# A change to a kernel

A Trainium2 kernel in raw Bass. Each change is traced through the code before it is run; then its result is given, and at the end why.

## The inputs

The reference program's inputs, by name, type and shape:

~~~text
x: float32 [64, 32, 256]
ctx_512: float32 [64, 257, 64]
L0_xattn_Wq: float32 [256, 256]
L0_xattn_Wkv_expand: float32 [512, 64]
L0_xattn_Wout: float32 [256, 256]
L0_attn_g_norm: float32 [256]
L0_attn_Wq: float32 [256, 2048]
L0_attn_Wkv: float32 [256, 256]
L0_attn_Wout: float32 [2048, 256]
L0_attn_g_out: float32 [256]
L0_ffn_Wr: float32 [16, 256]
L0_ffn_br: float32 [16]
L0_ffn_W1: float32 [1024, 256]
L0_ffn_W2: float32 [256, 1024]
L1_xattn_Wq: float32 [2048, 256]
L1_xattn_w_kc_q: float32 [16, 128, 192]
L1_xattn_w_kc_kv: float32 [16, 128, 64]
L1_xattn_W_qr: float32 [16, 192, 64]
L1_xattn_W_kr: float32 [16, 64, 64]
L1_xattn_Wo: float32 [256, 2048]
L1_attn_Wq: float32 [16, 256, 16]
L1_attn_bq: float32 [16, 16]
L1_attn_Wk: float32 [4, 256, 16]
L1_attn_bk: float32 [4, 16]
L1_attn_Wv: float32 [4, 256, 16]
L1_attn_bv: float32 [4, 16]
L1_ffn_router_w: float32 [256, 8]
L1_ffn_gate_w: float32 [8, 256, 512]
L1_ffn_up_w: float32 [8, 256, 512]
L1_ffn_down_w: float32 [8, 512, 256]
~~~

## The kernel

This version passes the check below. Parts that the changes do not touch are left out, as marked.

~~~python
import concourse.bass as bass
from concourse import mybir
from contextlib import ExitStack
F32 = mybir.dt.float32
BF16 = mybir.dt.bfloat16
I32 = mybir.dt.int32
U32 = mybir.dt.uint32
ALU = mybir.AluOpType
ACT = mybir.ActivationFunctionType
X_AXIS = mybir.AxisListType.X
P = 128
BATCH, SEQ, DIM = 64, 32, 256
KEYS, CTX = 257, 64
TOKENS = BATCH * SEQ
TILES = TOKENS // P
TB = P // SEQ
KC = DIM // P
HEADS = 16
HD = DIM // HEADS
GROUPS = 4
PER = HEADS // GROUPS
DH = 128
LN_EPS = 1e-5
MASKED = -1e30
C_IDENT = 0
C_QMASK = 128
C_RMASK = 132
C_CAUSAL = 136
# ... lines 29 to 42 left out
class Link:
    def __init__(self, engine, semaphore, per):
        self.engine, self.semaphore, self.per = engine, semaphore, per
    def tile(self, t):
        self.base, self.made = t * self.per, 0
    def __call__(self, instruction):
        self.made += 1
        assert self.made <= self.per
        instruction.then_inc(self.semaphore, 1)
        self.engine.wait_ge(self.semaphore, self.base + self.made)
    def end(self):
        assert self.made == self.per, (self.made, self.per)
def run_steps(engine, step, first, last, full_from, full_to, unroll=2, tiles=TILES):
# ... lines 56 to 67 left out
class Moments:
# ... lines 69 to 79 left out
    def roots(self, engine, semaphore, eps, scale=1.0):
        link = Link(engine, semaphore, Root.LINKS + 5)
# ... lines 82 to 86 left out
        link(self.nc.vector.tensor_scalar(self.work[:, 0:TILES], self.moments[:, :, 1], scale, eps, ALU.mult, ALU.add))
        self.factors = self.root(link)
        link.end()
    def apply(self, t, x, out):
        return self.nc.vector.tensor_scalar(out, x, row(self.moments, t)[:, 0:1], self.factors[:, bass.ds(t, 1)],
                                            ALU.subtract, ALU.mult)
class RowNorm:
# ... lines 94 to 102 left out
    def __call__(self, link, x, out):
# ... lines 104 to 109 left out
        return nc.vector.tensor_scalar(out, x, self.moments[:, 0:1], rstd, ALU.subtract, ALU.mult)
class Root:
# ... lines 112 to 117 left out
    def __call__(self, link):
        v = self.nc.vector
        link(v.tensor_scalar(self.guess.bitcast(I32), self.v.bitcast(I32), 1, None, ALU.logical_shift_right))
        link(v.tensor_scalar(self.y0.bitcast(I32), self.guess.bitcast(I32), -1.0, float(self.MAGIC), ALU.mult, ALU.add))
        for y, three, out in ((self.y0, 3.0, self.y1), (self.y1, 12.0, self.y2)):
            self.square(link, y)
            link(v.scalar_tensor_tensor(out=out, in0=self.a, scalar=three, in1=y, op0=ALU.subtract, op1=ALU.mult))
        self.square(link, self.y2)
        link(v.tensor_scalar(self.b, self.a, -0.5 / 16 ** 3, 1.5 / 16, ALU.mult, ALU.add))
        link(v.tensor_tensor(self.y3, self.y2, self.b, ALU.mult))
        return self.y3
    def square(self, link, y):
        v = self.nc.vector
        if self.n == 1:
            link(v.scalar_tensor_tensor(out=self.a, in0=y, scalar=self.v, in1=y, op0=ALU.mult, op1=ALU.mult))
        else:
            link(v.tensor_tensor(self.b, y, self.v, ALU.mult))
            link(v.tensor_tensor(self.a, self.b, y, ALU.mult))
def wait_count(engine, semaphore, count):
    if not isinstance(count, int) or count > 0:
        engine.wait_ge(semaphore, count)
def small_attention(nc, name, scope, moments, x_sb, consts, ident, ident16, causal16, loaded, cross, w, ctx32=None, beside=None, background=None):
    sb, pb, sem = scope(name)
    kin = CTX if cross else P
    kchunks = 1 if cross else KC
# ... lines 143 to 151 stand in the diff
    probsT = sb("probsT", [P, HEADS * SEQ])
    top = sb("top", [P, HEADS])
    total = sb("total", [P, HEADS])
    inverse = sb("inverse", [P, HEADS])
    oT = sb("oT", [P, KC, P])
# ... lines 157 to 169 stand in the diff
        @block.tensor
        def _(pe):
            for s, n in loaded:
                pe.wait_ge(s, n)
            def turn(t):
                pe.wait_ge(xn_ready, t + 1)
                for c in range(KC):
                    last = nc.tensor.transpose(ps_T[:, c * P:(c + 1) * P], xn[:, c * P:(c + 1) * P], ident)
                last.then_inc(turned, 1)
            def keys_queries(t):
                pe.wait_ge(xnT_ready, t + 1)
                for m in range(KC):
                    for c in range(kchunks):
                        nc.tensor.matmul(ps_k[:, m * P:(m + 1) * P], w["k"][:, c, m * P:(m + 1) * P],
                                         srcT[:, c, :, 0, :], start=(c == 0), stop=(c == kchunks - 1))
                for m in range(KC):
                    for c in range(KC):
                        last = nc.tensor.matmul(ps_q[:, m * P:(m + 1) * P], w["q"][:, c, m * P:(m + 1) * P],
                                                xnT[:, c, :], start=(c == 0), stop=(c == KC - 1))
                last.then_inc(qk_made, 1)
            def values(t, half):
                wait_count(pe, v_ready, 2 * t + half)
                for n in range(2):
                    b = 2 * half + n
                    for c in range(kchunks):
# ... lines 195 to 221 stand in the diff
                    half = slice(64 * p, 64 * p + 64)
                    for b in range(TB):
                        at = ((p * KC + m) * TB + b) * SEQ
                        last = nc.tensor.matmul(ps_o[half, m * P + b * SEQ:m * P + (b + 1) * SEQ],
                                                v_blocks[u][:, b * GROUPS + g, :, :].rearrange("p h d -> p (h d)"),
                                                probsT[:, at:at + SEQ], start=True, stop=True)
                last.then_inc(o_made, 1)
            def finish(t):
                pe.wait_ge(oT_ready, t + 1)
                for c in range(KC):
                    if cross:
                        last = nc.tensor.matmul(ps_out[:, 0:DIM], oT[:, c, :], w["o"][:, c, :], start=(c == 0), stop=(c == KC - 1))
                    else:
                        last = nc.tensor.transpose(ps_out[:, c * P:(c + 1) * P], oT[:, c, :], ident)
# ... lines 236 to 260 stand in the diff
        if beside:
            block.gpsimd(beside)
        @block.scalar
        def _(act):
            def turned_out(t):
                act.wait_ge(turned, t + 1)
                wait_count(act, v_made, 2 * t)
                last = nc.scalar.copy(xnT[:, :, :], ps_T.rearrange("p (c t) -> p c t", c=KC))
                if cross:
                    last = nc.scalar.copy(srcT[:, 0, :, :, :], ctx32[:, bass.ds(t, 1), :].rearrange("p a (b k) -> p (a b) k", b=TB)
                                          .unsqueeze(2).to_broadcast([CTX, TB, 4, SEQ]))
                else:
                    for c in range(KC):
# ... lines 274 to 286 stand in the diff
                if half == 0:
                    wait_count(act, o_made, t - 1)
                for r in range(PER):
                    src = ps_v[:, :].rearrange("p (b n) -> p b n", b=2)[:, :, 0:vw]
                    if cross:
                        src = src.rearrange("p b (g r d) -> p b g r d", g=GROUPS, r=PER)[:, :, :, r, :]
                    else:
                        src = src.rearrange("p b (g d) -> p b g d", g=GROUPS)
# ... lines 295 to 300 stand in the diff
                if cross:
                    nc.scalar.copy(oT[:, :, :], o_view).then_inc(oT_ready, 1)
                else:
                    for m in range(KC):
                        last = nc.scalar.activation(oT[:, m, :], o_view[:, m, :], ACT.Identity, bias=w["bv"][:, m:m + 1])
                    last.then_inc(oT_ready, 1)
            def exponentials(t):
                act.wait_ge(shifted_ready, t + 1)
                nc.scalar.activation(exps[:, :, :], shifted[:, :, :], ACT.Exp).then_inc(exps_ready, 1)
# ... lines 310 to 317 stand in the diff
                    values_out(i + 1, 1 - u, 0)
# ... lines 319 to 334 stand in the diff
                    mask = consts[:, C_QMASK:C_QMASK + PER]
# ... lines 336 to 386 stand in the diff
    out_norm = RowNorm(nc, sb, "out_norm", consts, EPS_LN)
    xn = sb("xn", [P, DIM])
    xnT = [sb(f"xnT{u}", [P, KC, P]) for u in range(2)]
    xn4T = sb("xn4T", [P, KC, TB, 4, SEQ])
    qT = sb("qT", [P, GROUPS, TB, PER, SEQ])
    qT_squared = sb("qT_squared", [P, GROUPS, TB, PER, SEQ])
    k_squared = sb("k_squared", [P, DH])
    k_work = sb("k_work", [P, 8])
    k_sum = sb("k_sum", [P, 1])
    k_root = Root(nc, k_work)
    k_norm = sb("k_norm", [P, DH])
    kT = [sb(f"kT{u}", [P, P]) for u in range(2)]
    v4 = [sb(f"v4{u}", [P, TB, DH]) for u in range(2)]
    q_work = sb("q_work", [P, 8 * HEADS])
    q_root = Root(nc, q_work, HEADS)
    scaled = sb("scaled", [P, HEADS, SEQ])
    exps = sb("exps", [P, HEADS, SEQ])
    probs = sb("probs", [P, HEADS * SEQ])
    probsT = sb("probsT", [P, GROUPS, TB, SEQ])
    total = sb("total", [P, HEADS])
    inverse = sb("inverse", [P, HEADS])
    oT = sb("oT", [P, PER, GROUPS, P])
    out_normed = sb("out_normed", [P, DIM])
    out_scaled = sb("out_scaled", [P, DIM])
    ps_T, ps_k, ps_v = pb("ps_T"), pb("ps_k"), pb("ps_v")
    ps_q = [pb("ps_q0"), pb("ps_q1")]
    ps_scores, ps_o, ps_out = pb("ps_scores"), pb("ps_o"), pb("ps_out")
    ps_norms = ps_T[:, DIM:DIM + HEADS]
    ps_kT = ps_k[:, DH:DH + P]
    names = ("xn_ready turned xnT_ready k_made k_sum_ready k_normed k_turned kT_ready v_made v_ready q_made q_ready "
             "squares_ready scores_made scaled_ready exps_ready probs_ready o_made oT_ready out_made x_ready "
             "dve_roots dve_k dve_q dve_tail dve_out").split()
    s = {n: sem(n) for n in names}
    with nc.Block() as block:
        @block.tensor
        def _(pe):
            for semaphore, n in loaded:
                pe.wait_ge(semaphore, n)
            def queries(t, u, g):
                if g == 0:
                    pe.wait_ge(s["xnT_ready"], t + 1)
                wait_count(pe, s["q_ready"], 4 * t + g - 1)
                for h in range(PER):
                    head = PER * g + h
                    for c in range(KC):
                        last = nc.tensor.matmul(ps_q[g % 2][:, h * P:(h + 1) * P], wq[:, c, head * DH:(head + 1) * DH],
                                                xnT[u][:, c, :], start=(c == 0), stop=(c == KC - 1))
                last.then_inc(s["q_made"], 1)
            def turn(t):
                pe.wait_ge(s["xn_ready"], t + 1)
                wait_count(pe, s["scaled_ready"], t - 1)
                for c in range(KC):
                    last = nc.tensor.transpose(ps_T[:, c * P:(c + 1) * P], xn[:, c * P:(c + 1) * P], ident)
                last.then_inc(s["turned"], 1)
# ... lines 441 to 446 left out
            def turn_keys(t):
                pe.wait_ge(s["k_normed"], t + 1)
                nc.tensor.transpose(ps_kT, k_norm[:, :], ident).then_inc(s["k_turned"], 1)
# ... lines 450 to 456 left out
            def scores(t, u, g, more):
                if g == 0:
                    pe.wait_ge(s["kT_ready"], t + 1)
                    wait_count(pe, s["scaled_ready"], t)
                    if more:
                        pe.wait_ge(s["xnT_ready"], t + 2)
                pe.wait_ge(s["squares_ready"], 4 * t + g + 1)
                for b in range(TB):
                    at = g * TB + b
                    nc.tensor.matmul(ps_scores[:, at * SEQ:(at + 1) * SEQ], qT[:, g, b, :, :].rearrange("p h q -> p (h q)"),
                                     kT[u][:, b * SEQ:(b + 1) * SEQ], start=True, stop=True)
                    last = nc.tensor.matmul(ps_norms[:, at:at + 1], qT_squared[:, g, b, :, :].rearrange("p h q -> p (h q)"),
                                            ones, start=True, stop=True)
                last.then_inc(s["scores_made"], 1)
            def weigh(t, u, r):
                if r == 0:
                    pe.wait_ge(s["v_ready"], t + 1)
                    pe.wait_ge(s["probs_ready"], t + 1)
                wait_count(pe, s["oT_ready"], 4 * t + r)
                rows = slice(SEQ * r, SEQ * (r + 1))
# ... lines 477 to 479 left out
                last.then_inc(s["o_made"], 1)
# ... lines 481 to 510 left out
        def _(act):
            for semaphore, n in loaded:
                act.wait_ge(semaphore, n)
            def queries_out(t, g):
                act.wait_ge(s["q_made"], 4 * t + g + 1)
                nc.scalar.copy(qT[:, g, :, :, :].rearrange("p b h q -> p h b q"),
                               ps_q[g % 2][:, :].rearrange("p (h b q) -> p h b q", h=PER, b=TB)).then_inc(s["q_ready"], 1)
# ... lines 518 to 524 left out
            def key_sums(t):
                act.wait_ge(s["k_made"], t + 1)
                nc.scalar.activation(k_squared[:, :], ps_k[:, 0:DH], ACT.Square, accum_out=k_sum[:, :]).then_inc(s["k_sum_ready"], 1)
            def keys_out(t, u):
                act.wait_ge(s["k_turned"], t + 1)
                nc.scalar.copy(kT[u][:, :], ps_kT).then_inc(s["kT_ready"], 1)
            def outputs_out(t, r):
                act.wait_ge(s["o_made"], 4 * t + r + 1)
                nc.scalar.copy(oT[:, r, :, :], ps_o[:, :].rearrange("p (g t) -> p g t", g=GROUPS)).then_inc(s["oT_ready"], 1)
            def values_out(t, u):
                act.wait_ge(s["v_made"], t + 1)
                nc.scalar.copy(v4[u][:, :, :], ps_v[:, :].rearrange("p (b d) -> p b d", b=TB)).then_inc(s["v_ready"], 1)
            def exponentials(t):
                act.wait_ge(s["scaled_ready"], t + 1)
                nc.scalar.activation(exps[:, :, :], scaled[:, :, :], ACT.Exp).then_inc(s["exps_ready"], 1)
# ... lines 540 to 556 left out
        def _(pool):
            def step(i, u, live):
                for g in range(GROUPS):
                    if live(0):
                        pool.wait_ge(s["q_ready"], 4 * i + g + 1)
                        flat = qT[:, g, :, :, :].rearrange("p b h q -> p (b h q)")
                        nc.gpsimd.tensor_tensor(qT_squared[:, g, :, :, :].rearrange("p b h q -> p (b h q)"), flat, flat,
                                                ALU.mult).then_inc(s["squares_ready"], 1)
            run_steps(pool, step, 0, TILES - 1, 0, TILES - 1, 1)
        @block.vector
        def _(dve):
# ... lines 568 to 575 left out
            def normalise_keys(t):
# ... lines 577 to 581 left out
                nc.vector.tensor_scalar(k_norm[:, :], ps_k[:, 0:DH], rstd, 256.0, ALU.mult, ALU.mult).then_inc(s["k_normed"], 1)
            def softmax_head(t):
                dve.wait_ge(s["scores_made"], 4 * t + 4)
                q_link.tile(t)
                q_link(nc.vector.tensor_scalar(q_work[:, 0:HEADS], ps_norms, 256.0, eps_l2, ALU.mult, ALU.add))
                rstd = q_root(q_link)
                nc.vector.tensor_tensor(scaled[:, :, :], ps_scores[:, :].rearrange("p (h k) -> p h k", h=HEADS),
                                        rstd.unsqueeze(2).to_broadcast([P, HEADS, SEQ]), ALU.mult).then_inc(s["scaled_ready"], 1)
                q_link.end()
            def softmax_tail(t):
                dve.wait_ge(s["exps_ready"], t + 1)
                tail.tile(t)
                tail(nc.vector.reduce_sum(total[:, :], exps[:, :, :], axis=X_AXIS))
                tail(nc.vector.reciprocal(inverse[:, :], total[:, :]))
                tail(nc.vector.tensor_tensor(probs[:, :].rearrange("p (h k) -> p h k", h=HEADS), exps[:, :, :],
                                             inverse[:, :].unsqueeze(2).to_broadcast([P, HEADS, SEQ]), ALU.mult))
                nc.vector.transpose(probsT[:, :, :, :].rearrange("p g b q -> p (g b q)"), probs[:, :]).then_inc(s["probs_ready"], 1)
                tail.end()
# ... lines 600 to 620 left out
def block_routed_ffn(nc, name, scope, moments, x_sb, consts, ident, loaded, wr, br, w1, w2, sel16, background=None):
    sb, pb, sem = scope(name)
    blocks, top_k, chunks = 16, 4, 8
    xn = sb("xn", [P, DIM])
    xnT = sb("xnT", [P, KC, P])
# ... lines 626 to 631 left out
    mask = sb("mask", [P, blocks])
# ... lines 633 to 635 left out
    ps_T, ps_router, ps_out = pb("ps_T"), pb("ps_router"), pb("ps_out")
# ... lines 637 to 640 left out
    s = {n: sem(n) for n in names}
    with nc.Block() as block:
# ... lines 643 to 645 left out
        def _(pe):
            for semaphore, n in loaded:
                pe.wait_ge(semaphore, n)
            def turn(t):
                pe.wait_ge(s["xn_ready"], t + 1)
                for c in range(KC):
                    last = nc.tensor.transpose(ps_T[:, c * P:(c + 1) * P], xn[:, c * P:(c + 1) * P], ident)
                last.then_inc(s["turned"], 1)
# ... lines 654 to 658 left out
            def turn_mask(t):
                pe.wait_ge(s["mask_ready"], t + 1)
                nc.tensor.transpose(ps_router[0:blocks, P:2 * P], mask[:, :], ident).then_inc(s["mask_turned"], 1)
            def up(t):
                for half in range(2):
                    wait_count(pe, s["h_ready"], 2 * t + half - 1)
# ... lines 665 to 697 left out
        def _(act):
            def maskT_out(t):
                act.wait_ge(s["mask_turned"], t + 1)
                nc.scalar.copy(maskT[:, :], ps_router[0:blocks, P:2 * P]).then_inc(s["maskT_ready"], 1)
            def gelu(t, u):
                for half in range(2):
                    act.wait_ge(s["h_made"], 2 * t + half + 1)
# ... lines 705 to 707 left out
            def turned_out(t):
                act.wait_ge(s["turned"], t + 1)
                nc.scalar.copy(xnT[:, :, :], ps_T[:, 0:DIM].rearrange("p (c t) -> p c t", c=KC)).then_inc(s["xnT_ready"], 1)
# ... lines 711 to 719 left out
        def _(dve):
# ... lines 721 to 727 left out
            def choose(t):
# ... lines 729 to 739 left out
                nc.vector.tensor_scalar(mask[:, :], rank[:, :], float(top_k), None, ALU.is_lt).then_inc(s["mask_ready"], 1)
                router.end()
            def apply_mask(t, u):
                dve.wait_ge(s["h_ready"], 2 * t + 2)
                dve.wait_ge(s["spread"], t + 1)
                nc.vector.tensor_tensor(masked[u][:, :, :].rearrange("p f t -> p (f t)"), ps_mask[:, :],
                                        hidden[u][:, :, :].rearrange("p f t -> p (f t)"), ALU.mult).then_inc(s["masked_ready"], 1)
# ... lines 747 to 763 left out
def fold_weights(nc, name, scope, consts, ident, loaded, raw, a_w, b_w, lastT, last_roped, diag):
    sb, pb, sem = scope(name)
    half = HEADS // 2
# ... lines 767 to 776 left out
    s = {n: sem(n) for n in names}
    with nc.Block() as block:
        @block.gpsimd
        def _(pool):
# ... lines 781 to 788 left out
            nc.gpsimd.tensor_tensor(last_cos[:, :], kv[:, :], cos, ALU.mult).then_inc(s["last_products"], 1)
            nc.gpsimd.tensor_tensor(last_sin[:, low], kv[:, high], sin[:, low], ALU.mult).then_inc(s["last_products"], 1)
            nc.gpsimd.tensor_tensor(last_sin[:, high], kv[:, low], sin[:, high], ALU.mult).then_inc(s["last_products"], 1)
# ... lines 792 to 800 left out
        def _(pe):
# ... lines 802 to 840 left out
            nc.tensor.transpose(ps_last[:, 0:BATCH], last_twice[:, :, :].rearrange("b n d -> b (n d)"),
                                ident[0:BATCH, 0:BATCH]).then_inc(s["last_turned"], 1)
# ... lines 843 to 860 left out
        def _(act):
# ... lines 862 to 866 left out
            nc.scalar.copy(lastT[:, :], ps_last[:, 0:BATCH]).then_inc(s["last_out"], 1)
def latent_attention(nc, name, scope, moments, x_sb, consts, ident, ctx_d, last_roped, a_w, b_w, lastT, diag, background=None):
    sb, pb, sem = scope(name)
# ... lines 870 to 872 left out
    xnT = sb("xnT", [P, KC, P])
# ... lines 874 to 878 left out
    kT = [sb(f"kT{u}", [P, TB, KEYS]) for u in range(2)]
    exps = [sb(f"exps{u}", [P, blocks, KEYS]) for u in range(2)]
    top = sb("top", [P, blocks])
    total = [sb(f"total{u}", [P, blocks]) for u in range(2)]
    inverse = [sb(f"inverse{u}", [P, blocks]) for u in range(2)]
# ... lines 884 to 887 left out
    ps_scores = pb("ps_scores", 2048)
    ps_t = [pb("ps_t0"), pb("ps_t1")]
    ps_o, ps_m = pb("ps_o"), pb("ps_m")
# ... lines 891 to 893 left out
    s = {n: sem(n) for n in names}
    with nc.Block() as block:
# ... lines 896 to 934 left out
        def _(pe):
            def turn(t):
                pe.wait_ge(s["xn_ready"], t + 1)
                wait_count(pe, s["k_out"], 2 * t)
                wait_count(pe, s["x_ready"], t - 2)
                for c in range(KC):
                    last = nc.tensor.transpose(ps_m[:, c * P:(c + 1) * P], xn[:, c * P:(c + 1) * P], ident)
                last.then_inc(s["turned"], 1)
# ... lines 943 to 973 left out
            def scores(t, u, b):
                if b == 0:
                    pe.wait_ge(s["q_out"], 2 * t + 2)
                    pe.wait_ge(s["k_out"], 2 * t + 2)
                for k in range(blocks):
                    wait_count(pe, s["exps_ready"], 4 * (TB * t + b) - 3 + k)
                    rows = slice(64 * (k % 2), 64 * (k % 2) + 64)
                    last = nc.tensor.matmul(ps_scores[:, 512 * k:512 * k + KEYS],
                                            qT[u][rows, b, 4 * (k // 2):4 * (k // 2) + 4, :].rearrange("p m q -> p (m q)"),
                                            kT[u][rows, b, :], start=True, stop=True)
                last.then_inc(s["scores_made"], 1)
            def turn_exps(n, v):
                pe.wait_ge(s["exps_ready"], 4 * n + 4)
# ... lines 987 to 989 left out
                nc.tensor.transpose(ps_o[0:blocks, DIM:DIM + P], exps[v][:, :, KEYS - 1], ident).then_inc(s["last_turned"], 1)
# ... lines 991 to 995 left out
            def weigh(n, v, t_par, diag_count, b, is_last):
# ... lines 997 to 1004 left out
                nc.tensor.matmul(ps_o[:, 0:DIM], lastT_exps[v][:, :], diag[t_par][:, b, :], start=True, stop=False,
                                 skip_group_check=True)
# ... lines 1007 to 1059 left out
        def _(act):
            def exponentials(t, b, k):
                if k == 0:
                    act.wait_ge(s["top_ready"], TB * t + b + 1)
                v = b % 2
                nc.scalar.activation(exps[v][:, k, :], ps_scores[:, 512 * k:512 * k + KEYS], ACT.Exp, bias=top[:, k:k + 1],
                                     accum_out=total[v][:, k:k + 1]).then_inc(s["exps_ready"], 1)
            def turned_out(t):
                act.wait_ge(s["turned"], t + 1)
                nc.scalar.copy(xnT[:, :, :], ps_m[:, 0:DIM].rearrange("p (c t) -> p c t", c=KC)).then_inc(s["xnT_ready"], 1)
            def queries_out(t, u, part):
                act.wait_ge(s["q_made"], 2 * t + part + 1)
                nc.scalar.copy(qT[u][:, :, 4 * part:4 * part + 4, :].rearrange("p b m q -> p m b q"),
                               ps_m[:, :].rearrange("p (m b q) -> p m b q", m=4, b=TB)).then_inc(s["q_out"], 1)
            def keys_out(t, u, part):
                if part == 0:
                    nc.scalar.copy(kT[u][:, :, KEYS - 1], lastT[:, bass.ds(t * TB, TB)])
                act.wait_ge(s["k_turned"], 2 * t + part + 1)
                nc.scalar.copy(kT[u][:, 2 * part:2 * part + 2, 0:nkeys], ps_m[:, :].rearrange("p (b n) -> p b n", b=2))\
                  .then_inc(s["k_out"], 1)
# ... lines 1080 to 1083 left out
            def exps_out(n, v):
                act.wait_ge(s["turned1"], n + 1)
                nc.scalar.copy(expsT[v][1][:, :, :], ps_t[1][:, :].rearrange("p (k q) -> p k q", k=blocks)).then_inc(s["out1"], 1)
# ... lines 1087 to 1108 left out
        def _(dve):
# ... lines 1110 to 1113 left out
            def maxima(n):
                dve.wait_ge(s["scores_made"], n + 1)
                view = ps_scores[:, :].rearrange("p (k n) -> p k n", k=blocks)[:, :, 0:KEYS]
                nc.vector.tensor_reduce(top[:, :], view, X_AXIS, ALU.max, negate=True).then_inc(s["top_ready"], 1)
            def exps_out(n, v):
                dve.wait_ge(s["last_turned"], n + 1)
                nc.vector.tensor_copy(lastT_exps[v][:, :], ps_o[0:blocks, DIM:DIM + P]).then_inc(s["last_out"], 1)
                nc.vector.reciprocal(inverse[v][:, :], total[v][:, :]).then_inc(s["dve_inverse"], 1)
# ... lines 1122 to 1150 left out
def route_tokens(nc, name, scope, moments, x_sb, consts, ident, loaded, router_w, xn_all, best_prob, position, slot_expert, sorted_x):
    sb, pb, sem = scope(name)
    flat = TILES * EXPERTS
    xn = sb("xn", [P, DIM])
    xnT = sb("xnT", [P, KC, P])
    ones = sb("ones", [P, P])
    logits, exps, denominator, prob, score, own, counts, sum_a, sum_b, rows = (
        sb(n, [P, TILES, EXPERTS]) for n in "logits exps denominator prob score own counts sum_a sum_b rows".split())
# ... lines 1159 to 1164 left out
    ps_T, ps_logits, ps_before, ps_counts = pb("ps_T"), pb("ps_logits"), pb("ps_before"), pb("ps_counts")
    names = "xn_ready turned xnT_ready xn_kept logits_made logits_out exps_ready chosen counted placed ones_ready dve_roots dve_route scattered".split()
    s = {n: sem(n) for n in names}
    with nc.Block() as block:
# ... lines 1169 to 1189 left out
        def _(act):
            def step(t, u, live):
                act.wait_ge(s["turned"], t + 1)
                nc.scalar.copy(xnT[:, :, :], ps_T[:, 0:DIM].rearrange("p (c t) -> p c t", c=KC)).then_inc(s["xnT_ready"], 1)
                nc.scalar.copy(row(xn_all, t), xn[:, :]).then_inc(s["xn_kept"], 1)
            run_steps(act, step, 0, TILES - 1, 0, TILES - 1, 1)
            act.wait_ge(s["logits_out"], TILES)
            nc.scalar.activation(exps[:, :, :], logits[:, :, :], ACT.Exp, scale=-1.0).then_inc(s["exps_ready"], 1)
        @block.vector
        def _(dve):
# ... lines 1200 to 1215 left out
            dve.wait_ge(s["exps_ready"], 1)
# ... lines 1217 to 1264 left out
def expert_ffn(nc, name, scope, ident, loaded, gate_w, up_w, down_w, slot_expert, sorted_x, sorted_y):
    sb, pb, sem = scope(name)
# ... lines 1267 to 1277 left out
    s = {n: sem(n) for n in names}
    with nc.Block() as block:
# ... lines 1280 to 1294 left out
        def _(pe):
# ... lines 1296 to 1299 left out
            def turn(j, u):
                pe.wait_ge(s[f"x_got{u}"], 8 * j + 16 - 8 * u)
                for c in range(KC):
                    last = nc.tensor.transpose(ps_x[:, c * P:(c + 1) * P], x_in[u][:, c * P:(c + 1) * P], ident)
                last.then_inc(s["x_turned"], 1)
# ... lines 1305 to 1336 left out
        def _(act):
            def step(j, u, live):
# ... lines 1339 to 1342 left out
                if live(1):
                    act.wait_ge(s["x_turned"], j + 2)
                    nc.scalar.copy(xT[1 - u][:, :, :], ps_x[:, 0:DIM].rearrange("p (c t) -> p c t", c=KC)).then_inc(s["xT_ready"], 1)
                if live(-1):
# ... lines 1347 to 1349 left out
                    nc.scalar.copy(y_out[1 - u][:, :], ps_y[:, 0:DIM]).then_inc(s["y_ready"], 1)
            run_steps(act, step, -1, SLOTS, 3, SLOTS - 2, 2, SLOTS)
        @block.vector
        def _(dve):
            def step(j, u, live):
# ... lines 1355 to 1357 left out
                if live(0):
                    dve.wait_ge(s["silu_ready"], j + 1)
                    dve.wait_ge(s["lifted"], j + 1)
                    nc.vector.tensor_tensor(hidden[:, :], silu[:, :], ps_u[u][:, :], ALU.mult).then_inc(s["hidden_ready"], 1)
            run_steps(dve, step, 0, SLOTS, 1, SLOTS - 1, 2, SLOTS)
def combine(nc, name, scope, x_sb, best_prob, position, sorted_y, out):
    sb, pb, sem = scope(name)
    y_in = sb("y_in", [P, TILES, DIM])
    got = [sem(f"got{t}") for t in range(TILES)]
    added, stored = sem("added"), sem("stored")
    out_v = out.rearrange("(t p) n -> p t n", p=P)
    part = 4
    with nc.Block() as block:
# ... lines 1371 to 1376 left out
        def _(dve):
            for t in range(TILES):
                dve.wait_ge(got[t], 16)
                nc.vector.scalar_tensor_tensor(out=x_sb[:, t, :], in0=y_in[:, t, :], scalar=best_prob[:, t:t + 1],
                                               in1=x_sb[:, t, :], op0=ALU.mult, op1=ALU.add).then_inc(added, 1)
# ... lines 1382 to 1387 left out
def program(nc, d, out):
# ... lines 1389 to 1394 left out
    with outer:
        def scope(name, stack=outer):
            def sb(n, shape, dt=F32):
                return stack.enter_context(nc.sbuf_tensor(f"{name}_{n}", shape, dt))
            def pb(n, width=512, dt=F32):
                return stack.enter_context(nc.psum_tensor(f"{name}_{n}", [P, width], dt))
            def sem(n):
                semaphore = nc.alloc_semaphore(f"{name}_{n}")
                if stack is not outer:
                    of_phase.append(semaphore)
                return semaphore
            return sb, pb, sem
        sb, pb, sem = scope("all")
        x_sb = sb("x", [P, TILES, DIM])
        consts = sb("consts", [P, C_ALL])
        ident16 = sb("ident16", [P, P], BF16)
        causal16 = sb("causal16", [P, HEADS * SEQ // 2], BF16)
        ident = consts[:, C_IDENT:C_IDENT + P]
        x_part = 4
        got_consts, got_x = sem("got_consts"), [sem(f"got_x{n}") for n in range(TILES // x_part)]
        made16 = sem("made16")
# ... lines 1416 to 1421 left out
        got_c = sem("got_c")
# ... lines 1423 to 1428 left out
        got_d = sem("got_d")
# ... lines 1430 to 1432 left out
        e_bias = {n: sb(f"e_{n}", [P, KC]) for n in ("bq", "bk", "bv")}
        f_r = sb("f_r", [P, KC, EXPERTS])
        got_e = sem("got_e")
        sorted_x = nc.dram_tensor("sorted_x", (SLOTS * P, DIM), F32, kind="Internal").ap()
        sorted_y = nc.dram_tensor("sorted_y", (SLOTS * P, DIM), F32, kind="Internal").ap()
        zero_filled, zeros_made, got_f = sem("zero_filled"), sem("zeros_made"), sem("got_f")
# ... lines 1439 to 1444 left out
        got_a = sem("got_a")
# ... lines 1446 to 1450 left out
        got_b, b_scaled = sem("got_b"), sem("b_scaled")
        def chunks(ap):
            return ap.rearrange("(c p) n -> p c n", p=P)
        with nc.Block() as block:
# ... lines 1455 to 1473 left out
            def _(dve):
# ... lines 1475 to 1477 left out
                nc.vector.tensor_copy(ident16[:, :], ident).then_inc(made16, 1)
# ... lines 1479 to 1485 left out
        def scale_b(pool):
            pool.wait_ge(got_b, 80)
            for c in range(KC):
                nc.gpsimd.tensor_scalar(b_q[:, c, :], b_q[:, c, :], b_g[:, c:c + 1], None, ALU.mult).then_inc(b_scaled, 1)
                nc.gpsimd.tensor_scalar(b_kv[:, c, :], b_kv[:, c, :], b_g[:, c:c + 1], None, ALU.mult).then_inc(b_scaled, 1)
# ... lines 1491 to 1513 left out
        def load_d(sp):
# ... lines 1515 to 1521 left out
            for dst, src in ((e_q, d["e_wq"]), (e_k, d["e_wk"]), (e_v, d["e_wv"]), (f_r, d["f_wr"])):
                sp.dma_start(dst[:, :, :], chunks(src)).then_inc(got_e, 16)
# ... lines 1524 to 1526 left out
            sp.dma_start(sorted_x.rearrange("(j p) n -> p j n", p=P), zeros[:, :].unsqueeze(1).to_broadcast([P, SLOTS, DIM]))\
              .then_inc(zero_filled, 16)
        phase = ExitStack()
        with phase:
            block_routed_ffn(nc, "ffn0", lambda n: scope(n, phase), moments, x_sb, consts, ident, [(got_c, 64)],
# ... lines 1532 to 1534 left out
        with phase:
            fold_weights(nc, "fold", lambda n: scope(n, phase), consts, ident, [(got_d, 7 * 16)], raw,
# ... lines 1537 to 1543 left out
        def load_experts(sp, dst, src):
            for e in range(EXPERTS):
                sp.dma_start(dst[:, e, :, :], chunks(src[e])).then_inc(got_f, 16)
# ... lines 1547 to 1552 left out
        with phase:
            latent_attention(nc, "xattn1", lambda n: scope(n, phase), moments, x_sb, consts, ident, d["ctx"], last_roped,
# ... lines 1555 to 1558 left out
        with phase:
            small_attention(nc, "attn1", lambda n: scope(n, phase), moments, x_sb, consts, ident, ident16[:, :], causal16[:, :],
# ... lines 1561 to 1563 left out
        with phase:
            own_sb, _, _ = scope("moe_tokens", phase)
            best_prob = own_sb("best_prob", [P, TILES])
            position = own_sb("position", [P, TILES], U32)
            slot_expert = own_sb("slot_expert", [P, SLOTS], I32)
            with ExitStack() as inner:
                xn_all = scope("moe_x", inner)[0]("xn_all", [P, TILES, DIM])
                route_tokens(nc, "route", lambda n: scope(n, inner), moments, x_sb, consts, ident, [(got_e, 7 * 16), (zero_filled, 16)],
                             f_r, xn_all, best_prob, position, slot_expert, sorted_x)
            release_semaphores()
            with ExitStack() as inner:
                expert_ffn(nc, "experts", lambda n: scope(n, inner), ident, [(got_f, 16 * 3 * EXPERTS)],
                           f_gate, f_up, f_down, slot_expert, sorted_x, sorted_y)
            release_semaphores()
            with ExitStack() as inner:
                combine(nc, "combine", lambda n: scope(n, inner), x_sb, best_prob, position, sorted_y, out)
def _tables(np):
    t = np.zeros((P, C_ALL), np.float32)
    p = np.arange(P)
# ... lines 1583 to 1589 stand in the diff
    t[:, C_LOWER:C_LOWER + 256] = (i < i[:, None]).reshape(-1)
    t[:, C_STEPS:C_STEPS + 16] = 128 * i
    t[:, C_RANKS:C_RANKS + 8] = 8 - i[:8]
    t[:, C_SLOT:C_SLOT + 24] = np.arange(24)
    t[:16, C_SEL:C_SEL + 1024] = (np.arange(1024) // 64) == i[:, None]
    freq = (np.float32(1.0) / np.float32(10000.0) ** (np.arange(0, CTX, 2, dtype=np.float32) / np.float32(CTX)))
    angle = np.arange(KEYS, dtype=np.float32)[:, None] * freq[None, :].astype(np.float32)
    cos = np.repeat(np.cos(angle), 2, axis=-1)
    sin = np.repeat(np.sin(angle), 2, axis=-1)
    sin[:, :CTX // 2] *= -1
    t[:, C_COS:C_COS + P] = cos[:2 * P].reshape(P, 2 * CTX)
    t[:, C_SIN:C_SIN + P] = sin[:2 * P].reshape(P, 2 * CTX)
    t[:, C_LASTCOS:C_LASTCOS + CTX] = cos[-1]
    t[:, C_LASTSIN:C_LASTSIN + CTX] = sin[-1]
    t[:, C_ONE] = 1
    return t
def kernel(**inputs):
# ... lines 1607 to 1612 left out
    laid = {
# ... lines 1614 to 1636 left out
        "e_wk": _np.repeat(a["L1_attn_Wk"].transpose(1, 0, 2), PER, axis=1).reshape(DIM, DIM),
        "e_wv": a["L1_attn_Wv"].transpose(1, 0, 2).reshape(DIM, GROUPS * HD),
        "e_bq": a["L1_attn_bq"].reshape(KC, P).T,
        "e_bk": _np.repeat(a["L1_attn_bk"], PER, axis=0).reshape(KC, P).T,
        "e_bv": _np.repeat(a["L1_attn_bv"], PER, axis=0).reshape(KC, P).T,
# ... lines 1642 to 1656 left out
~~~

## The check

Each version is built for the chip and then run in the instruction-level simulator with its race detector on. The run must end, and the outputs must be finite and agree with the reference within bounds. A version can fail by a data race, a semaphore race, a deadlock, NaN or inf, wrong values, a read of memory that it has not written, or a refusal by the build. The simulator fills memory that was never written with NaN and refuses most reads of bytes that still belong to an earlier tile.

## Change 1, to the kernel above

~~~diff
--- before.py
+++ after.py
@@ -143,9 +143,10 @@
     xn = sb("xn", [P, DIM])
     xnT = sb("xnT", [P, KC, P])
     srcT = sb("srcT", [kin, kchunks, TB, 4, SEQ])
-    q_blocks = [sb(f"q_blocks{u}", [P, KC, TB, PER, SEQ]) for u in range(2)]
-    kT = [sb(f"kT{u}", [P, KC, P]) for u in range(2)]
+    q_blocks = sb("q_blocks", [P, KC, TB, PER, SEQ])
+    kT = sb("kT", [P, KC, P])
     v_blocks = [sb(f"v_blocks{u}", [P, TB * GROUPS, PER, HD]) for u in range(2)]
+    scores_sb = sb("scores", [P, HEADS * SEQ])
     shifted = sb("shifted", [P, HEADS, SEQ])
     exps = sb("exps", [P, HEADS, SEQ])
     probs = sb("probs", [P, HEADS * SEQ])
@@ -157,13 +158,14 @@
     ps_Tk = pb("ps_Tk")
     ps_T, ps_k = ps_Tk[:, 0:DIM], ps_Tk[:, DIM:2 * DIM]
     ps_q, ps_v = pb("ps_q"), pb("ps_v")
-    ps_scores = [pb(f"ps_scores{u}", 1024) for u in range(2)]
-    ps_o = pb("ps_o")
+    ps_scores = [pb("ps_scores0"), pb("ps_scores1")]
+    ps_pT, ps_o = pb("ps_pT"), pb("ps_o")
     ps_out = ps_o
     vw = DIM if cross else GROUPS * HD
     xn_ready, turned, xnT_ready = sem("xn_ready"), sem("turned"), sem("xnT_ready")
     qk_made, v_made, q_ready, k_ready, v_ready = (sem(n) for n in ("qk_made", "v_made", "q_ready", "k_ready", "v_ready"))
-    scores_made, shifted_ready, exps_ready = sem("scores_made"), sem("shifted_ready"), sem("exps_ready")
+    scores_made, scores_out, shifted_ready, exps_ready = (sem(n) for n in ("scores_made", "scores_out", "shifted_ready", "exps_ready"))
+    probs_turned, probsT_ready = sem("probs_turned"), sem("probsT_ready")
     probs_ready, o_made, oT_ready, out_made, x_ready = (sem(n) for n in ("probs_ready", "o_made", "oT_ready", "out_made", "x_ready"))
     dve_roots, dve_s1, dve_s2 = (sem(n) for n in ("dve_roots", "dve_s1", "dve_s2"))
     with nc.Block() as block:
@@ -195,27 +197,28 @@
                         last = nc.tensor.matmul(ps_v[:, n * DIM:n * DIM + vw], srcT[:, c, b, :, :].rearrange("p r k -> p (r k)"),
                                                 w["v"][:, c, :], start=(c == 0), stop=(c == kchunks - 1))
                 last.then_inc(v_made, 1)
-            def scores(t, u, g):
-                if g == 0:
-                    pe.wait_ge(q_ready, t + 1)
-                    pe.wait_ge(k_ready, t + 1)
-                    wait_count(pe, shifted_ready, t - 1)
-                    for p in range(2):
-                        nc.tensor.matmul(ps_scores[u][:, 512 * p:512 * p + 256], ident16, causal16, start=True, stop=False,
-                                         skip_group_check=True)
-                m, p = g // 2, g % 2
-                half = slice(64 * p, 64 * p + 64)
-                for b in range(TB):
-                    at = 512 * p + (m * TB + b) * SEQ
-                    last = nc.tensor.matmul(ps_scores[u][:, at:at + SEQ],
-                                            q_blocks[u][half, m, b, :, :].rearrange("p h q -> p (h q)"),
-                                            kT[u][half, m, b * SEQ:(b + 1) * SEQ], start=False, stop=True,
-                                            skip_group_check=True)
-                if g == GROUPS - 1:
-                    last.then_inc(scores_made, 1)
+            def scores(t):
+                pe.wait_ge(q_ready, t + 1)
+                pe.wait_ge(k_ready, t + 1)
+                wait_count(pe, scores_out, t)
+                for p in range(2):
+                    nc.tensor.matmul(ps_scores[p][:, 0:256], ident16, causal16, start=True, stop=False, skip_group_check=True)
+                    half = slice(64 * p, 64 * p + 64)
+                    for m in range(KC):
+                        for b in range(TB):
+                            rows = slice(b * SEQ, (b + 1) * SEQ)
+                            last = nc.tensor.matmul(ps_scores[p][rows, m * P:(m + 1) * P], kT[half, m, rows],
+                                                    q_blocks[half, m, b, :, :].rearrange("p h q -> p (h q)"),
+                                                    start=False, stop=True, skip_group_check=True)
+                last.then_inc(scores_made, 1)
+            def turn_probs(t):
+                pe.wait_ge(probs_ready, t + 1)
+                for g in range(GROUPS):
+                    last = nc.tensor.transpose(ps_pT[:, g * P:(g + 1) * P], probs[:, g * P:(g + 1) * P], ident)
+                last.then_inc(probs_turned, 1)
             def weigh(t, u):
                 pe.wait_ge(v_ready, 2 * t + 2)
-                pe.wait_ge(probs_ready, t + 1)
+                pe.wait_ge(probsT_ready, t + 1)
                 wait_count(pe, x_ready, t)
                 for g in range(GROUPS):
                     m, p = g // 2, g % 2
@@ -236,25 +239,21 @@
                 last.then_inc(out_made, 1)
             def step(i, u, live):
                 if live(0):
-                    scores(i, u, 0)
+                    scores(i)
+                if live(-1):
+                    turn_probs(i - 1)
                 if live(1):
                     keys_queries(i + 1)
-                if live(0):
-                    scores(i, u, 1)
                 if live(-1):
                     weigh(i - 1, 1 - u)
                 if live(1):
                     values(i + 1, 0)
-                if live(0):
-                    scores(i, u, 2)
                 if live(-1):
                     finish(i - 1)
-                if live(0):
-                    scores(i, u, 3)
+                if live(2):
+                    turn(i + 2)
                 if live(1):
                     values(i + 1, 1)
-                if live(2):
-                    turn(i + 2)
             run_steps(pe, step, -2, TILES, 2, TILES - 3)
         if background:
             block.sync(background)
@@ -274,13 +273,13 @@
                         last = nc.scalar.copy(srcT[:, c, :, :, :], ps_T[:, c * P:(c + 1) * P].rearrange("p (b k) -> p b k", b=TB)
                                               .unsqueeze(2).to_broadcast([P, TB, 4, SEQ]))
                 last.then_inc(xnT_ready, 1)
-            def keys_out(t, u):
+            def keys_out(t):
                 act.wait_ge(qk_made, t + 1)
                 if cross:
-                    last = nc.scalar.copy(kT[u][:, :, :], ps_k.rearrange("p (c t) -> p c t", c=KC))
+                    last = nc.scalar.copy(kT[:, :, :], ps_k.rearrange("p (c t) -> p c t", c=KC))
                 else:
                     for m in range(KC):
-                        last = nc.scalar.activation(kT[u][:, m, :], ps_k[:, m * P:(m + 1) * P], ACT.Identity, bias=w["bk"][:, m:m + 1])
+                        last = nc.scalar.activation(kT[:, m, :], ps_k[:, m * P:(m + 1) * P], ACT.Identity, bias=w["bk"][:, m:m + 1])
                 last.then_inc(k_ready, 1)
             def values_out(t, u, half):
                 act.wait_ge(v_made, 2 * t + half + 1)
@@ -295,6 +294,9 @@
                     dst = v_blocks[u][:, half * 8:(half + 1) * 8, r, :].rearrange("p (b g) d -> p b g d", b=2)
                     last = nc.scalar.activation(dst, src, ACT.Copy, scale=consts[:, C_RMASK + r:C_RMASK + r + 1])
                 last.then_inc(v_ready, 1)
+            def probsT_out(t):
+                act.wait_ge(probs_turned, t + 1)
+                nc.scalar.copy(probsT[:, :], ps_pT[:, :]).then_inc(probsT_ready, 1)
             def outputs_out(t):
                 act.wait_ge(o_made, t + 1)
                 o_view = ps_o[:, 0:DIM].rearrange("p (c t) -> p c t", c=KC)
@@ -310,8 +312,12 @@
             for s, n in loaded:
                 act.wait_ge(s, n)
             def step(i, u, live):
+                if live(-1):
+                    probsT_out(i - 1)
                 if live(1):
-                    keys_out(i + 1, 1 - u)
+                    keys_out(i + 1)
+                if live(0):
+                    exponentials(i)
                 if live(-1):
                     outputs_out(i - 1)
                 if live(1):
@@ -319,16 +325,14 @@
                     values_out(i + 1, 1 - u, 1)
                 if live(2):
                     turned_out(i + 2)
-                if live(0):
-                    exponentials(i)
             run_steps(act, step, -2, TILES, 2, TILES - 3)
         @block.vector
         def _(dve):
-            s1, s2 = Link(dve, dve_s1, 1), Link(dve, dve_s2, 3)
+            s1, s2 = Link(dve, dve_s1, 1), Link(dve, dve_s2, 2)
             for s, n in loaded:
                 dve.wait_ge(s, n)
             moments.roots(dve, dve_roots, EPS_LN)
-            def queries_out(t, u):
+            def queries_out(t):
                 dve.wait_ge(qk_made, t + 1)
                 for m in range(KC):
                     src = ps_q[:, m * P:(m + 1) * P].rearrange("p (b q) -> p b q", b=TB)
@@ -336,51 +340,54 @@
                     src = src.unsqueeze(2).to_broadcast([P, TB, PER, SEQ])
                     mask = mask.unsqueeze(1).unsqueeze(3).to_broadcast([P, TB, PER, SEQ])
                     if cross:
-                        last = nc.vector.tensor_tensor(q_blocks[u][:, m, :, :, :], src, mask, ALU.mult)
+                        last = nc.vector.tensor_tensor(q_blocks[:, m, :, :, :], src, mask, ALU.mult)
                     else:
                         last = None
                         for b in range(TB):
                             last = nc.vector.scalar_tensor_tensor(
-                                out=q_blocks[u][:, m, b, :, :], in0=src[:, b, :, :], scalar=w["bq"][:, m:m + 1],
+                                out=q_blocks[:, m, b, :, :], in0=src[:, b, :, :], scalar=w["bq"][:, m:m + 1],
                                 in1=mask[:, b, :, :], op0=ALU.add, op1=ALU.mult)
                 last.then_inc(q_ready, 1)
             def softmax_tail(t):
                 dve.wait_ge(exps_ready, t + 1)
-                wait_count(dve, o_made, t)
                 s2.tile(t)
                 s2(nc.vector.reduce_sum(total[:, :], exps[:, :, :], axis=X_AXIS))
                 s2(nc.vector.reciprocal(inverse[:, :], total[:, :]))
-                s2(nc.vector.tensor_tensor(probs[:, :].rearrange("p (h k) -> p h k", h=HEADS), exps[:, :, :],
-                                           inverse[:, :].unsqueeze(2).to_broadcast([P, HEADS, SEQ]), ALU.mult))
-                nc.vector.transpose(probsT[:, :], probs[:, :]).then_inc(probs_ready, 1)
                 s2.end()
+                wait_count(dve, probs_turned, t)
+                nc.vector.tensor_tensor(probs[:, :].rearrange("p (h k) -> p h k", h=HEADS), exps[:, :, :],
+                                        inverse[:, :].unsqueeze(2).to_broadcast([P, HEADS, SEQ]), ALU.mult).then_inc(probs_ready, 1)
             def residual(t):
                 dve.wait_ge(out_made, t + 1)
                 nc.vector.tensor_tensor(row(x_sb, t), row(x_sb, t), ps_out[:, 0:DIM], ALU.add).then_inc(x_ready, 1)
                 dve.wait_ge(x_ready, t + 1)
                 moments.take(t, row(x_sb, t))
-            def softmax_head(t, u):
+            def softmax_head(t):
                 dve.wait_ge(scores_made, t + 1)
+                for p in range(2):
+                    last = nc.vector.transpose(scores_sb[:, p * 256:(p + 1) * 256], ps_scores[p][:, 0:256])
+                last.then_inc(scores_out, 1)
+                dve.wait_ge(scores_out, t + 1)
                 s1.tile(t)
-                view = ps_scores[u][:, :].rearrange("p (a h k) -> p a h k", a=2, k=SEQ)[:, :, 0:HEADS // 2, :]
-                s1(nc.vector.reduce_max(top[:, :].rearrange("p (a h) -> p a h", a=2), view, axis=X_AXIS))
-                nc.vector.tensor_tensor(shifted[:, :, :].rearrange("p (a h) k -> p a h k", a=2), view,
-                                        top[:, :].rearrange("p (a h) -> p a h", a=2).unsqueeze(3).to_broadcast([P, 2, HEADS // 2, SEQ]),
+                view = scores_sb[:, :].rearrange("p (h k) -> p h k", h=HEADS)
+                s1(nc.vector.reduce_max(top[:, :], view, axis=X_AXIS))
+                nc.vector.tensor_tensor(shifted[:, :, :], view, top[:, :].unsqueeze(2).to_broadcast([P, HEADS, SEQ]),
                                         ALU.subtract).then_inc(shifted_ready, 1)
                 s1.end()
             def normalise(t):
                 wait_count(dve, turned, t)
                 moments.apply(t, row(x_sb, t), xn[:, :]).then_inc(xn_ready, 1)
             def step(i, u, live):
+                if live(0):
+                    softmax_head(i)
+                if live(1):
+                    queries_out(i + 1)
                 if live(2):
                     normalise(i + 2)
-                if live(1):
-                    queries_out(i + 1, 1 - u)
+                if live(0):
+                    softmax_tail(i)
                 if live(-1):
                     residual(i - 1)
-                if live(0):
-                    softmax_head(i, u)
-                    softmax_tail(i)
             run_steps(dve, step, -2, TILES, 2, TILES - 3)
 def shared_key_attention(nc, name, scope, moments, x_sb, consts, ident, loaded, wq, wkv, wo, g_out):
     sb, pb, sem = scope(name)
@@ -1583,7 +1590,7 @@
     t[:, C_IDENT:C_IDENT + P] = np.eye(P)
     t[:, C_QMASK:C_QMASK + PER] = ((p // HD % PER)[:, None] == np.arange(PER)) * HD ** -0.5
     t[:, C_RMASK:C_RMASK + 4] = (p // SEQ)[:, None] == np.arange(4)
-    t[:, C_CAUSAL:C_CAUSAL + SEQ] = np.where(np.arange(SEQ) > (p % SEQ)[:, None], MASKED, 0.0)
+    t[:, C_CAUSAL:C_CAUSAL + SEQ] = np.where(np.arange(SEQ) < (p % SEQ)[:, None], MASKED, 0.0)
     t[:, C_BEFORE:C_BEFORE + P] = p[:, None] < p
     t[:, C_LN:C_LN + 3] = LN_EPS, LN_EPS ** 2, 1e-12
     i = np.arange(16)
~~~

### Trace

1. Hunks in order.
   - Buffers: `q_blocks` and `kT` go from two copies to one. `scores_sb` [128, 512] is new.
   - PSUM: `ps_scores` becomes two one-bank tensors. `ps_pT` is new. `ps_Tk` (holding `ps_T` and `ps_k`) is unchanged.
   - Semaphores: `scores_out`, `probs_turned` and `probsT_ready` are new.
   - PE: `scores(t)` swaps operands, `turn_probs` is new, `weigh` waits on `probsT_ready`, and `turn(i + 2)` moves ahead of `values(i + 1, 1)`.
   - ACT: `keys_out` loses its index, `probsT_out` is new, and `exponentials` moves earlier.
   - DVE: `s2` counts 2, the head transposes scores, the tail no longer transposes probs, and the step is reordered.
   - Table: the causal comparison is flipped.

2. Space and banks. SBUF shrinks: 4 KiB and 1 KiB per partition leave, 2 KiB arrives. PSUM is `ps_Tk`, `ps_q`, `ps_v`, two score banks, `ps_pT` and `ps_o`: 7 of 8 banks. This closes.

3. Operand legality. `kT[half, m, rows]` is [64, 32] and the moving operand is [64, 128], so the output is [32, 128] at partitions 0, 32, 64 or 96. Those are legal column-tile starts. Among the products, row tile 64p writes only bank p, so different row tiles of the products never share a bank. The mask matmul covers all 128 partitions and 256 columns with `start=True`, so every later `start=False` product adds onto set bits. Each quadrant and column block receives one product. `nc.vector.transpose` has one PSUM input and an SBUF output, which the Vector engine may do.

4. Layout. Score bank p holds partition 32b+k, column 128m+32h+q. The 32×32 block transpose gives partition 32b+q, column 256p+128m+32h+k, so the reduction over the last 32 is over keys. `turn_probs` transposes 128-column group (p,m): partition 32h+k, column (2p+m)·128+32b+q. `weigh` reads `((p * KC + m) * TB + b) * SEQ`, the same place. `v_blocks` has partition (r k), which matches.

5. Mask. The partition is now the key and the free index is the query. `np.arange(SEQ) < (p % SEQ)` masks query < key, which is right. Lines that build `causal16` are left out; its 256 columns need the same 32 repeated eight times, as the old layout also did.

6. Single `q_blocks` and `kT`: can tile i+1 overwrite them during `scores(i)`? Both writers wait `qk_made >= i + 2`. That increment comes from `keys_queries(i + 1)`, issued after `scores(i)`. The Trainium skill's TensorE page states that matmuls complete in program order, so the reads are over. At i=0, `scores(0)` waits `q_ready` and `k_ready` at 1, which also frees `ps_q` and `ps_k` for `keys_queries(1)`. This closes.

7. Score path. `scores(5)` waits `scores_out >= 5`, so the head of tile 4 has emptied both banks. The DVE wait `scores_out >= t + 1` covers the read of `scores_sb`. The next transpose into it comes after `softmax_tail` waited on `exps_ready`, hence after the subtraction completed. `s1` makes 1 and `s2` makes 2, as declared.

8. Probabilities. The DVE waits `probs_turned >= t` before rewriting `probs`. Is `exps` rewritten while the product reads it? `exponentials(t)` follows `probsT_out(t - 1)` on ACT, which waits `probs_turned >= t`, and that follows `probs_ready >= t`. The same chain guards `inverse`, since `reciprocal` follows `exps_ready >= t + 1`. `ps_pT` is rewritten by `turn_probs(i - 1)` after `weigh(i - 2)` waited `probsT_ready >= i - 1`. `probsT` is rewritten after `turn_probs(i - 1)`, behind `weigh(i - 2)`. All close.

9. Deadlock, middle trip i=5.
   - PE needs queries 5, keys 5 and probs 4, all from step 4.
   - DVE `softmax_head(5)` needs only `scores(5)`. `softmax_tail(5)` needs exps 5 and probs_turned 5, from `turn_probs(4)`.
   - ACT `exponentials(5)` needs `shifted_ready` 6 and precedes `outputs_out(4)`, which `finish(4)` needs. Nothing on DVE before `softmax_head(5)` in that step needs `finish(4)`.
   - `residual(4)` comes last, and `weigh(5)` in step 6 waits for it.
   - `values(6, 1)` waits `v_ready >= 13`, from `values_out(6, ., 0)`.
   - Last trip, i=16: `turn_probs(15)`, `weigh(15)`, `finish(15)`. No cycle.

10. Moving `turn(i + 2)`. It writes `ps_T`, columns 0 to 255 of bank `ps_Tk`. ACT's `keys_out(i + 1)` reads `ps_k`, columns 256 to 511 of the same bank. What orders them? Formerly `values(i + 1, 1)` stood in front, waiting `v_ready >= 2i + 3`. That increment is from `values_out(i + 1, ., 0)`, queued behind `keys_out(i + 1)` on strict-FIFO ACT. That wait now comes after the turn.

11. Steady trip i=5: `finish(4)` waits `oT_ready >= 5`, from `outputs_out(4)`, queued on ACT after `keys_out(6)`. So `turn(7)` is ordered there. The replacement exists only where `live(-1)` holds.

12. First trips. At i=-1 PE runs `keys_queries(0)`, `values(0, 0)`, `turn(1)`, `values(0, 1)`. `values(0, 0)` waits count 0, so nothing. `turn(1)` waits only `xn_ready >= 2`. DVE's `normalise(1)` gives that after `queries_out(0)`, which waits `qk_made >= 1`, and after `turned >= 1`. None of these depends on ACT finishing `keys_out(0)`. At i=0, `scores(0)` waits `k_ready >= 1`, the older keys; `values(1, 0)` waits `v_ready >= 2`, from step -1; `turn(2)` waits `xn_ready >= 3`, again via DVE only. `keys_out(1)` is unordered with `turn(2)`.

13. Is this harmful with disjoint columns? The Trainium skill's PSUM page says a TensorE write and a ScalarE read in one bank and quadrant at once collide even on disjoint columns, and asks for guards by bank. Both accesses span all 128 partitions. The printed shared-key code guards just this kind of pair: `scores` waits `xnT_ready` at `t + 2` before writing `ps_norms`, columns beside `ps_T` in one bank. In likely timing ACT ends well before DVE finishes `queries_out` and `normalise`, so actual overlap is doubtful; a detector working by order still sees no edge.

14. Remaining reuse: `turn(i + 2)` against `turned_out(i + 1)` is ordered by `xnT_ready >= i + 2` in `keys_queries(i + 1)`. `srcT` is guarded by `v_made >= 2t`. `ps_o` is guarded by `x_ready >= t` and `oT_ready`. All close.

15. Weighing. Layout, mask, counts and buffers hold. The one fault is the bank `ps_Tk` in the first two trips, where PE's transpose and ACT's key copy have no order after `turn` moved ahead of `values(., 1)`. The forecast is a data race of the PSUM bank kind; a pass remains possible if only a collision in time is reported.

Verdict before the run: it fails with a data race (chance of passing: 32 in 100).

### Result

The version failed with a data race.

~~~text
PsumBankConflict: PSUM bank conflict (core 0): PE WRITE(xattn0_ps_Tk) and the earlier Activation READ(xattn0_ps_Tk) both use PSUM bank 0, partitions 0-31, and nothing orders them: the earlier instruction is Activation instruction #3 and engine PE is only synchronized with Activation instructions through #2.
Prior Instruction I-546 : ACT TensorCopy wait:S[xattn0_qk_made]>=1 out=[dt.float32@xattn0_kT_set:[[256, 128], [1, 256]]] in=[dt.float32@xattn0_ps_Tk_set+256:[[512, 128], [1, 256]]]  update:S[xattn0_k_ready]++1
Current Instruction I-129 :  PE Matmult wait:S[xattn0_xn_ready]>=2 out=[dt.float32@xattn0_ps_Tk_set:[[512, 128], [1, 128]]] in=[dt.float32@all_consts_set:[[2017, 128], [1, 128]], dt.float32@xattn0_xn_set:[[256, 128], [1, 128]]] start_tensor_calc=True stop_tensor_calc=True is_transpose=True tile_size=(128, 128) tile_position=(0, 0) 
~~~

## Trying a fix

Step 12 found this, with steps 10 and 13. PE's transpose waiting `xn_ready` 2 is `turn(1)`; Activation #3 is `keys_out(0)`, reading `xattn0_ps_Tk` from column 256. A repair can put `keys_out(t - 1)` before `turn(t)`; its own count, `k_ready`, serves every trip.

~~~diff
--- before.py
+++ after.py
@@ -176,4 +176,5 @@
             def turn(t):
                 pe.wait_ge(xn_ready, t + 1)
+                wait_count(pe, k_ready, t)
                 for c in range(KC):
                     last = nc.tensor.transpose(ps_T[:, c * P:(c + 1) * P], xn[:, c * P:(c + 1) * P], ident)
~~~

`turn(t)` now follows the `t`th key copy, so `turn(1)` and `turn(2)` are ordered behind `keys_out(0)` and `keys_out(1)`; `turn(0)` needs no wait. No cycle arises: `keys_out(t - 1)` needs `qk_made` at `t`, issued on PE before the turn, and the ACT work ahead of it needs only earlier PE work. The next increment of `k_ready` needs `keys_queries(t)`, behind this wait. What remains is a second fault in the new layout or reuse that this one hid. Chance of passing: 87 in 100.

The patched version passed the check.

The patched version passed, so with the added wait the check finds neither this pair unordered nor a second fault; it was not run on a chip. The patch cures the fault and keeps the change, giving up only the overlap of `turn(t)` with `keys_out(t - 1)`. Putting `turn(i + 2)` back behind `values(i + 1, 1)` would also serve. "needs only earlier PE work" is false as written: `exponentials`, ahead on ACT, also waits `shifted_ready` from DVE. That DVE work waits in turn only for PE work issued before the turn and for earlier ACT work, so there is still no cycle.

## Why change 1 failed

The Trainium skill's PSUM page gives the deciding rule: a PE write and a ScalarE read of one bank and quadrant at the same time collide, even at disjoint columns.

Before the change `values(i + 1, 1)` stood ahead of the turn. Its wait `v_ready` >= 2i + 3 comes from `values_out`, queued behind `keys_out` on ACT.

On a chip the pair would give an error and wrong reads if the two coincided; whether they coincide in time is not run.

The trace in hindsight. The forecast was right, and by the real cause. Steps 10 and 12 decided it, and step 11 correctly confines the fault to trips where `live(-1)` does not hold. The recounted values agree: 7 banks, `v_ready` >= 13 for `values(6, 1)`, `oT_ready` >= 5 for `finish(4)`. Step 5 rested on left-out lines for `causal16`, and step 13's "actual overlap is doubtful" was a guess about timing. The message names a missing order, not a collision in time, which is how step 13 expected a detector working by order to see it. The pass of the patched version supports the flipped mask and the new layout, and shows no second failure in the simulator.

To carry over. When a PE write is moved ahead of another PE call, list the waits in the call it passes. For each PSUM bank and quadrant that the write shares with another engine's access, check in every trip, the first ones included, that some remaining wait orders the two, even at disjoint columns.
